# Attention output stage: the gate multiply moves from GpSimd to VectorE and is split from the norm multiply, with router logit evacuation reordered

A Trainium2 kernel in raw Bass, reviewed for correctness before it was run.

## The reference

~~~python
import numpy as np
import jax
import jax.numpy as jnp
def _softmax(x, axis=-1):
    return jax.nn.softmax(x, axis=axis)
def _gelu(x):
    return jax.nn.gelu(x, approximate=True)
def _silu(x):
    return jax.nn.silu(x)
def _sigmoid(x):
    return jax.nn.sigmoid(x)
def _layernorm(x, axis=-1, eps=1e-05):
    m = jnp.mean(x, axis=axis, keepdims=True)
    v = jnp.var(x, axis=axis, keepdims=True)
    return (x - m) / jnp.sqrt(v + eps)
def _scatter_add(tgt, idx, src, axis=0):
    return tgt.at[idx].add(src)
def _segment_sum(src, seg, n):
    return jax.ops.segment_sum(src, seg, n)
kernel_name = 'mk_adaln_d1_jaxref_r8_e18a4b'
def setup_inputs(seed: int=0):
    np.random.seed(seed)
    _w = jnp.asarray
    def _L0_attn_setup():
        import jax, jax.numpy as jnp
        import numpy as np
        B, L, HID = (2, 512, 256)
        H, D = (16, HID // 16)
        C = 64
        LOWR = 16
        GLN = 16.0
        EPS = 1e-05
        def _gla_forward(x, Wq, Wk, Wv, Wg1, Wg2, bg2, Wgate, norm_w, Wo):
            Bx, Lx, _ = x.shape
            NC = Lx // C
            scale = D ** (-0.5)
            def heads(y):
                return y.reshape(Bx, Lx, H, D).transpose(0, 2, 1, 3)
            q = heads(x @ Wq)
            k = heads(x @ Wk)
            v = heads(x @ Wv)
            gk = heads(jax.nn.log_sigmoid(x @ Wg1 @ Wg2 + bg2) / GLN)
            def chunked(y):
                return y.reshape(Bx, H, NC, C, D).transpose(2, 0, 1, 3, 4)
            qc, kc, vc = (chunked(q), chunked(k), chunked(v))
            Gc = jnp.cumsum(chunked(gk), axis=3)
            tril = jnp.tril(jnp.ones((C, C), bool))
            S0 = jnp.zeros((Bx, H, D, D), jnp.float32)
            def step(S, inp):
                Q, K, V, G = inp
                Gbase = G[:, :, 0]
                qg = Q * scale * jnp.exp(G)
                o_inter = jnp.einsum('bhld,bhdv->bhlv', qg, S)
                Qh = Q * jnp.exp(G - Gbase[:, :, None]) * scale
                Kh = K * jnp.exp(Gbase[:, :, None] - G)
                A = jnp.einsum('bhld,bhsd->bhls', Qh, Kh)
                A = jnp.where(tril, A, 0.0)
                o_intra = jnp.einsum('bhls,bhsv->bhlv', A, V)
                glast = G[:, :, -1]
                Ks = K * jnp.exp(glast[:, :, None] - G)
                S_new = S * jnp.exp(glast)[..., None] + jnp.einsum('bhld,bhlv->bhdv', Ks, V)
                return (S_new, o_inter + o_intra)
            S_final, o_chunks = jax.lax.scan(step, S0, (qc, kc, vc, Gc))
            o = o_chunks.transpose(1, 3, 0, 2, 4).reshape(Bx, Lx, H, D)
            o = o_chunks.transpose(1, 2, 0, 3, 4).reshape(Bx, H, Lx, D).transpose(0, 2, 1, 3)
            o = o * jax.lax.rsqrt(jnp.mean(o * o, axis=-1, keepdims=True) + EPS) * norm_w
            o = o.reshape(Bx, Lx, HID)
            g = x @ Wgate
            o = o * (g * jax.nn.sigmoid(g))
            return (o @ Wo, S_final)
        def _reference_tuple_inner(x, Wq, Wk, Wv, Wg1, Wg2, bg2, Wgate, norm_w, Wo):
            return _gla_forward(x, Wq, Wk, Wv, Wg1, Wg2, bg2, Wgate, norm_w, Wo)
        key = jax.random.key(seed)
        ks = jax.random.split(key, 10)
        s = lambda fan_in: 1.0 / np.sqrt(fan_in)
        return {'x': jax.random.normal(ks[0], (B, L, HID), jnp.float32), 'Wq': jax.random.normal(ks[1], (HID, HID), jnp.float32) * s(HID), 'Wk': jax.random.normal(ks[2], (HID, HID), jnp.float32) * s(HID), 'Wv': jax.random.normal(ks[3], (HID, HID), jnp.float32) * s(HID), 'Wg1': jax.random.normal(ks[4], (HID, LOWR), jnp.float32) * s(HID), 'Wg2': jax.random.normal(ks[5], (LOWR, HID), jnp.float32) * s(LOWR), 'bg2': jax.random.normal(ks[6], (HID,), jnp.float32) * 0.1, 'Wgate': jax.random.normal(ks[7], (HID, HID), jnp.float32) * s(HID), 'norm_w': jnp.ones((D,), jnp.float32), 'Wo': jax.random.normal(ks[8], (HID, HID), jnp.float32) * s(HID)}
    _L0_attn_in = _L0_attn_setup()
    def _L0_ffn_setup():
        import jax, jax.numpy as jnp
        import numpy as np
        B, T, C = (2, 128, 256)
        E, TOPK = (8, 2)
        F_MOE = 176
        F_SHARED = 704
        key = jax.random.key(seed)
        ks = jax.random.split(key, 9)
        s = 0.02
        return {'x': jax.random.normal(ks[0], (B, T, C), dtype=jnp.float32), 'gate_w': jax.random.normal(ks[1], (E, C), dtype=jnp.float32) * s, 'expert_fc1': jax.random.normal(ks[2], (E, F_MOE, C), dtype=jnp.float32) * s, 'expert_fc2': jax.random.normal(ks[3], (E, F_MOE, C), dtype=jnp.float32) * s, 'expert_proj': jax.random.normal(ks[4], (E, C, F_MOE), dtype=jnp.float32) * s, 'shared_fc1': jax.random.normal(ks[5], (F_SHARED, C), dtype=jnp.float32) * s, 'shared_fc2': jax.random.normal(ks[6], (F_SHARED, C), dtype=jnp.float32) * s, 'shared_proj': jax.random.normal(ks[7], (C, F_SHARED), dtype=jnp.float32) * s, 'shared_gate_w': jax.random.normal(ks[8], (1, C), dtype=jnp.float32) * s}
    _L0_ffn_in = _L0_ffn_setup()
    _L0_c = _w((lambda *s: np.random.randn(*s).astype(np.float32) * 0.05)(2, 256))
    _L0_wmod = _w((lambda *s: np.random.randn(*s).astype(np.float32) * 0.05)(256, 6 * 256) * 256 ** (-0.5))
    _d = {'L0_attn_x': _L0_attn_in['x'], 'L0_attn_Wq': _L0_attn_in['Wq'], 'L0_attn_Wk': _L0_attn_in['Wk'], 'L0_attn_Wv': _L0_attn_in['Wv'], 'L0_attn_Wg1': _L0_attn_in['Wg1'], 'L0_attn_Wg2': _L0_attn_in['Wg2'], 'L0_attn_bg2': _L0_attn_in['bg2'], 'L0_attn_Wgate': _L0_attn_in['Wgate'], 'L0_attn_norm_w': _L0_attn_in['norm_w'], 'L0_attn_Wo': _L0_attn_in['Wo'], 'L0_ffn_gate_w': _L0_ffn_in['gate_w'], 'L0_ffn_expert_fc1': _L0_ffn_in['expert_fc1'], 'L0_ffn_expert_fc2': _L0_ffn_in['expert_fc2'], 'L0_ffn_expert_proj': _L0_ffn_in['expert_proj'], 'L0_ffn_shared_fc1': _L0_ffn_in['shared_fc1'], 'L0_ffn_shared_fc2': _L0_ffn_in['shared_fc2'], 'L0_ffn_shared_proj': _L0_ffn_in['shared_proj'], 'L0_ffn_shared_gate_w': _L0_ffn_in['shared_gate_w'], 'L0_c': _L0_c, 'L0_wmod': _L0_wmod}
    _x0 = _d['L0_attn_x']
    _d['L0_attn_x'] = jax.random.normal(jax.random.fold_in(jax.random.key(seed), 1), (2, 1024, 256), dtype=_x0.dtype)
    del _x0
    return _d
def reference(L0_attn_x, L0_attn_Wq, L0_attn_Wk, L0_attn_Wv, L0_attn_Wg1, L0_attn_Wg2, L0_attn_bg2, L0_attn_Wgate, L0_attn_norm_w, L0_attn_Wo, L0_ffn_gate_w, L0_ffn_expert_fc1, L0_ffn_expert_fc2, L0_ffn_expert_proj, L0_ffn_shared_fc1, L0_ffn_shared_fc2, L0_ffn_shared_proj, L0_ffn_shared_gate_w, L0_c, L0_wmod):
    def _L0_attn_ref(x, Wq, Wk, Wv, Wg1, Wg2, bg2, Wgate, norm_w, Wo):
        import jax, jax.numpy as jnp
        import numpy as np
        B, L, HID = (2, 512, 256)
        H, D = (16, HID // 16)
        C = 64
        LOWR = 16
        GLN = 16.0
        EPS = 1e-05
        def _gla_forward(x, Wq, Wk, Wv, Wg1, Wg2, bg2, Wgate, norm_w, Wo):
            Bx, Lx, _ = x.shape
            NC = Lx // C
            scale = D ** (-0.5)
            def heads(y):
                return y.reshape(Bx, Lx, H, D).transpose(0, 2, 1, 3)
            q = heads(x @ Wq)
            k = heads(x @ Wk)
            v = heads(x @ Wv)
            gk = heads(jax.nn.log_sigmoid(x @ Wg1 @ Wg2 + bg2) / GLN)
            def chunked(y):
                return y.reshape(Bx, H, NC, C, D).transpose(2, 0, 1, 3, 4)
            qc, kc, vc = (chunked(q), chunked(k), chunked(v))
            Gc = jnp.cumsum(chunked(gk), axis=3)
            tril = jnp.tril(jnp.ones((C, C), bool))
            S0 = jnp.zeros((Bx, H, D, D), jnp.float32)
            def step(S, inp):
                Q, K, V, G = inp
                Gbase = G[:, :, 0]
                qg = Q * scale * jnp.exp(G)
                o_inter = jnp.einsum('bhld,bhdv->bhlv', qg, S)
                Qh = Q * jnp.exp(G - Gbase[:, :, None]) * scale
                Kh = K * jnp.exp(Gbase[:, :, None] - G)
                A = jnp.einsum('bhld,bhsd->bhls', Qh, Kh)
                A = jnp.where(tril, A, 0.0)
                o_intra = jnp.einsum('bhls,bhsv->bhlv', A, V)
                glast = G[:, :, -1]
                Ks = K * jnp.exp(glast[:, :, None] - G)
                S_new = S * jnp.exp(glast)[..., None] + jnp.einsum('bhld,bhlv->bhdv', Ks, V)
                return (S_new, o_inter + o_intra)
            S_final, o_chunks = jax.lax.scan(step, S0, (qc, kc, vc, Gc))
            o = o_chunks.transpose(1, 3, 0, 2, 4).reshape(Bx, Lx, H, D)
            o = o_chunks.transpose(1, 2, 0, 3, 4).reshape(Bx, H, Lx, D).transpose(0, 2, 1, 3)
            o = o * jax.lax.rsqrt(jnp.mean(o * o, axis=-1, keepdims=True) + EPS) * norm_w
            o = o.reshape(Bx, Lx, HID)
            g = x @ Wgate
            o = o * (g * jax.nn.sigmoid(g))
            return (o @ Wo, S_final)
        def _reference_tuple_inner(x, Wq, Wk, Wv, Wg1, Wg2, bg2, Wgate, norm_w, Wo):
            return _gla_forward(x, Wq, Wk, Wv, Wg1, Wg2, bg2, Wgate, norm_w, Wo)
        return _reference_tuple_inner(x, Wq, Wk, Wv, Wg1, Wg2, bg2, Wgate, norm_w, Wo)[0]
    def _L0_ffn_ref(x, gate_w, expert_fc1, expert_fc2, expert_proj, shared_fc1, shared_fc2, shared_proj, shared_gate_w):
        import jax, jax.numpy as jnp
        import numpy as np
        B, T, C = (2, 128, 256)
        E, TOPK = (8, 2)
        F_MOE = 176
        F_SHARED = 704
        b, t, c = x.shape
        xf = x.reshape(-1, c)
        n = xf.shape[0]
        router = xf @ gate_w.T
        probs = jax.nn.softmax(router.astype(jnp.float32), axis=1).astype(x.dtype)
        top_p, top_i = jax.lax.top_k(probs, TOPK)
        combine = jnp.zeros((n, E), dtype=x.dtype).at[jnp.arange(n)[:, None], top_i].set(top_p)
        h1 = jnp.einsum('nc,efc->enf', xf, expert_fc1)
        h2 = jnp.einsum('nc,efc->enf', xf, expert_fc2)
        h = jax.nn.silu(h1) * h2
        out_e = jnp.einsum('enf,ecf->enc', h, expert_proj)
        y = jnp.einsum('ne,enc->nc', combine, out_e)
        s1 = xf @ shared_fc1.T
        s2 = xf @ shared_fc2.T
        shared = jax.nn.silu(s1) * s2 @ shared_proj.T
        y = y + jax.nn.sigmoid(xf @ shared_gate_w.T) * shared
        return y.reshape(b, t, c)
    x = L0_attn_x
    mod = (_silu(L0_c) @ L0_wmod).reshape(L0_c.shape[0], 6, 1, -1)
    sa, ca, ga, sb, cb, gb = (mod[:, 0], mod[:, 1], mod[:, 2], mod[:, 3], mod[:, 4], mod[:, 5])
    ga = (2 * (ga >= 0) - 1) * jnp.maximum(jnp.abs(ga), 0.25)
    gb = (2 * (gb >= 0) - 1) * jnp.maximum(jnp.abs(gb), 0.25)
    h = _layernorm(x, axis=-1) * (1 + ca) + sa
    x = x + ga * _L0_attn_ref(h, L0_attn_Wq, L0_attn_Wk, L0_attn_Wv, L0_attn_Wg1, L0_attn_Wg2, L0_attn_bg2, L0_attn_Wgate, L0_attn_norm_w, L0_attn_Wo)
    h = _layernorm(x, axis=-1) * (1 + cb) + sb
    x = x + gb * _L0_ffn_ref(h, L0_ffn_gate_w, L0_ffn_expert_fc1, L0_ffn_expert_fc2, L0_ffn_expert_proj, L0_ffn_shared_fc1, L0_ffn_shared_fc2, L0_ffn_shared_proj, L0_ffn_shared_gate_w)
    return x
_drawn_inputs = setup_inputs
def setup_inputs(seed=0):
    import zlib
    import numpy as np
    out = dict(_drawn_inputs(seed))
    spreads = {'L0_attn_norm_w': (1.0, 0.2)}
    factors = {'L0_attn_Wg1': 3.544,
     'L0_attn_Wg2': 3.31,
     'L0_attn_bg2': 7.201,
     'L0_ffn_gate_w': 8.0,
     'L0_ffn_expert_fc1': 8.0,
     'L0_ffn_expert_fc2': 8.0,
     'L0_ffn_expert_proj': 8.0,
     'L0_ffn_shared_fc1': 8.0,
     'L0_ffn_shared_fc2': 8.0,
     'L0_ffn_shared_proj': 8.0,
     'L0_ffn_shared_gate_w': 8.0}
    for name, (base, spread) in spreads.items():
        noise = np.random.default_rng([zlib.crc32(name.encode()), seed]).standard_normal(out[name].shape)
        drawn = base * np.exp(spread * noise) if base else spread * noise
        out[name] = jnp.asarray(drawn.astype(out[name].dtype))
    for name, factor in factors.items():
        out[name] = (out[name] * factor).astype(out[name].dtype)
    return out
~~~

## The kernel before

This version passed the check below.

Parts that the change does not touch are left out, as marked.

~~~python
from contextlib import ExitStack
import concourse.bass as bass
from concourse import mybir
F32 = mybir.dt.float32
U32 = mybir.dt.uint32
I32 = mybir.dt.int32
ALU = mybir.AluOpType
ACT = mybir.ActivationFunctionType
AX_X = mybir.AxisListType.X
P = 128
BATCH, SEQ, HID = 2, 1024, 256
HEADS, HEAD = 16, 16
CHUNK = 64
LOWR = 16
GATE_NORM = 16.0
EPS = 1e-5
NE, TOPK, FE, FS = 8, 2, 176, 704
TOK = BATCH * SEQ
KC = HID // P
NTILE = TOK // P
BLK = 512
NBLK = TOK // BLK
BPB = SEQ // BLK
TPB = BLK // P
CPB = BLK // CHUNK
NPAIR = P // 32
FTS = (FS + P - 1) // P
ETILES = 39
ESLOTS = 40
EGRP = 8
EPAIRS = (ETILES + 1) // 2
# ... lines 32 to 34 left out
EPW = ODD0 + FE
XPAIRS = EGRP // 2
ESTRIDE = TOK + P
SPARE = ESLOTS - TOPK * TOK // P
XS_ROWS = NE * ESTRIDE + SPARE * P
NTH = NTILE // 2
HX = HID + 7
NOWHERE = 1 << 20
TRAIN = 8
X_TOK, X_W0, X_BATCH, X_TURN, X_DW, X_NONE, X_EXP = range(HID, HX)
NROUT = NE + 1
SCALE = HEAD ** -0.5
FTAIL = FS - (FTS - 1) * P
SH_F = [(f * P, min(P, FS - f * P)) for f in range(FTS)]
BANKS = {("G", 0): 0, ("G", 1): 1, ("V", 0): 0, ("HT", 0): 3, ("HT", 1): 1, ("K", 0): 1, ("RT", 0): 3, ("RX", 0): 3, ("K", 1): 0,
         ("Q", 0): 2, ("Q", 1): 0, ("V", 1): 1, ("KT", 0): 2, ("KT", 1): 3, ("XT", 0): 0, ("XT", 1): 1, ("WO", 0): 2,
         ("LR", 0): 3, ("WO", 1): 1, ("Z", 0): 2, ("Z", 1): 3}
MASK_ORDER = (2, 3, 0, 1)
FIRST_BANKS = {("V", 0): 4, ("K", 0): 5, ("K", 1): 2, ("Q", 0): 3}
TAIL_BANKS = {1: (3, 2), 2: (4, 5), 3: (0, 1), 4: (3, 2), 5: (4,)}
# ... lines 55 to 123 left out
SHARED_PARTS = [(kind, blk, i) for blk in range(NBLK - 1)
                for kind, n in (("U", FTS), ("D", 1)) for i in range(n)]
EARLY_UP = 1
SHARED_PARTS += [("U", NBLK - 1, f) for f in range(EARLY_UP)]
FILL_PLACES = [(4, "gates", 1), (4, "half", 1), (4, "second", 1), (4, "norm", 4), (4, "stats", 1), (4, "ln", 3),
               (4, "transposed", 2), (4, "top2", 1), (4, "scatter", len(SHARED_PARTS))]
FILL = {}
# ... lines 131 to 133 left out
UNITS = unit_order()
TURN = {key: n for n, (key, _) in enumerate(UNITS)}
BANK_OF = dict(UNITS)
LAST_IN_BANK = {key: next((k for k, w in reversed(UNITS[:n]) if w == at), None) for n, (key, at) in enumerate(UNITS)}
def free_dims(ap, dims):
    return bass.AP(ap.tensor, ap.offset, [list(ap.ap[0])] + [list(d) for d in dims])
def adaln_moe(nc, x, cT, wmod, wq, wk, wv, wg1, wg2, bg2, wgate, norm_w, wo,
              router, e_up, e_down, s_up, s_down, out):
    with ExitStack() as ctx:
        def sb(name, shape, dt=F32):
            return ctx.enter_context(nc.sbuf_tensor(name, shape, dt))
        def ps(name, shape):
            return ctx.enter_context(nc.psum_tensor(name, shape, F32))
        def sem(name):
            return ctx.enter_context(nc.semaphore(name))
        xs_dram = nc.dram_tensor("xs_sorted", (XS_ROWS, HX), F32, kind="Internal").ap()
        mod_dram = nc.dram_tensor("mod_rows", (BATCH, 4 * HID), F32, kind="Internal").ap()
        ys_dram = nc.dram_tensor("ys_tokens", (TOPK * TOK, HID), F32, kind="Internal").ap()
# ... lines 152 to 172 left out
        def part(n):
            taken[0] += n
            assert taken[0] <= 12288
            return arena[:, taken[0] - n:taken[0]]
        qeo = part(KC * BLK * 2).rearrange("p (g c h l) -> p g c h l", g=KC, c=CPB, h=2)
        kh = part(KC * BLK).rearrange("p (g n) -> p g n", g=KC)
# ... lines 179 to 202 left out
        tmask = sb("tmask", [P, KC, CPB, 32])
        sq = sb("sq", [P, 2, 512])
        yT = sb("yT", [P, KC, BLK])
        sg = sb("sg", [P, 2, KC, BLK])
        tmp = sb("tmp", [P, 2, HID])
        rows = sb("rows", [P, BATCH, 4, HID])
# ... lines 209 to 212 left out
        sgn, mag = tmp[:, 0, :], tmp[:, 1, :]
        csil_b = sg[:, 1, 0, 0:KC * 32].rearrange("p (k b n) -> p k b n", k=KC, b=BATCH)
        yflat = yT[:, :, :].rearrange("p k n -> p (k n)")
        mod_raw, mod_gain = yflat[:, 0:HID], yflat[:, HID:2 * HID]
        route = er_pos[:, :, :].rearrange("p k n -> p (k n)")
# ... lines 218 to 222 left out
        pprod = [route[:, i * BLK + 320:i * BLK + 384].rearrange("p (t e) -> p t e", t=NTH) for i in range(2)]
        tge = sg[:, 1, 0, 0:ESLOTS * NE].rearrange("p (i e) -> p i e", e=NE)
        tgap = sg[:, 1, 1, 0:ESLOTS * NE].rearrange("p (i e) -> p i e", e=NE)
        wq_sb, wk_sb, wv_sb, wgate_sb, wo_sb = (sb(n, [P, KC, HID]) for n in
                                                ("wq_sb", "wk_sb", "wv_sb", "wgate_sb", "wo_sb"))
# ... lines 228 to 280 left out
        goal_u = sb("goal_u", [P, ESLOTS], U32)
        row_step, row_gain = sq[:, 0, 0:HID], sq[:, 1, :].rearrange("p (a n) -> p a n", a=2)
        yout = er_pos[:, :, :].rearrange("p a (t c) -> p a t c", t=2)
        ld_x = [sem(f"ld_x{i}") for i in range(NBLK)]
        ld_c, ld_mod, ld_wg, ld_wgate, ld_wv, ld_wk, ld_wq, ld_wo, ld_rout, ld_sh, ld_ex = (
            sem(n) for n in ("ld_c", "ld_mod", "ld_wg", "ld_wgate", "ld_wv", "ld_wk", "ld_wq",
                             "ld_wo", "ld_rout", "ld_sh", "ld_ex"))
        xs_zero = sem("xs_zero")
        ones_ready = sem("ones_ready")
        const_pool, ident_ready, zero_ready, kv_full = sem("const_pool"), sem("ident_ready"), sem("zero_ready"), sem("kv_full")
        modf_ready, mod_stored, ld_rows = sem("modf_ready"), sem("mod_stored"), sem("ld_rows")
        unit_full, modr_full, nmr_ready, ld_modr = sem("unit_full"), sem("modr_full"), sem("nmr_ready"), sem("ld_modr")
        dve_step, act_step, pool_step = sem("dve_step"), sem("act_step"), sem("pool_step")
        csil_ready, csilb_ready, modc_ready, modr_ready, rows_ready = (
            sem(n) for n in ("csil_ready", "csilb_ready", "modc_ready", "modr_ready", "rows_ready"))
        ln_var, ln_rstd = [sem("ln1_var"), sem("ln2_var")], [sem("ln1_rstd"), sem("ln2_rstd")]
        xn_ready, ht_ready, tt_ready = sem("xn_ready"), sem("ht_ready"), sem("tt_ready")
        zabs_done, zmin_done, zln_done = sem("zabs_done"), sem("zmin_done"), sem("zln_done")
        r_ready, gbase_ready = sem("r_ready"), sem("gbase_ready")
        neg_ready, pos_ready, fac_ready = sem("neg_ready"), sem("pos_ready"), sem("fac_ready")
        sg_ready, v_ready, kh_ready, qeo_ready, qf_ready = (
            sem(n) for n in ("sg_ready", "v_ready", "kh_ready", "qeo_ready", "qf_ready"))
        ktok_ready, kvin_ready, state_ready, decay_ready, tst_ready = (
            sem(n) for n in ("ktok_ready", "kvin_ready", "state_ready", "decay_ready", "tst_ready"))
        at_full, atm_ready, set_used = (sem(n) for n in ("at_full", "atm_ready", "set_used"))
        ms_full = sem("ms_full")
        sq_ready, mln_done, rms_ready, m_ready, y_ready = (
            sem(n) for n in ("sq_ready", "mln_done", "rms_ready", "m_ready", "y_ready"))
        woev_done, x1_ready, h2tok_ready, h2T_ready = (
            sem(n) for n in ("woev_done", "x1_ready", "h2tok_ready", "h2T_ready"))
        logit_ready, sge_ready, sgate_ready = sem("logit_ready"), sem("sge_ready"), sem("sgate_ready")
        silu_done, hs_ready, shev_done = sem("silu_done"), sem("hs_ready"), sem("shev_done")
        picked_ready, rank_full, rank_read, dlog_ready, pexp_ready, posu_ready, texp_ready = (
            sem(n) for n in ("picked_ready", "rank_full", "rank_read", "dlog_ready", "pexp_ready", "posu_ready",
                             "texp_ready"))
        xs_ready, ld_xt, xt_full, xT_ready, up_full, esilu_done, h_ready = (
            sem("xs_ready"), [sem(f"ld_xt{i}") for i in range(XPAIRS)], sem("xt_full"), sem("xT_ready"),
            sem("up_full"), sem("esilu_done"), sem("h_ready"))
        hTp_full, hTe_ready, down_full, y_out, ys_stored = (
            sem("hTp_full"), sem("hTe_ready"), sem("down_full"), sem("y_out"), [sem(f"ys_st{i}") for i in range(4)])
        weights_ready, row_ready, end_ready = sem("weights_ready"), sem("row_ready"), sem("end_ready")
        gain_ready, sdn_scaled = sem("gain_ready"), sem("sdn_scaled")
        rt_ready = sem("rt_ready")
        goal_ready, texp1_ready, odd_ready = sem("goal_ready"), sem("texp1_ready"), sem("odd_ready")
        ld_y = [sem(f"ld_y{i}") for i in range(NBLK)]
        comb_done, out_stored = sem("comb_done"), [sem(f"out_stored{i}") for i in range(TPB)]
        def v_rows(s, t):
            return vpad_odd[:, t] if t < 2 and s % 2 else vpad[:, t]
        def released(key):
            kind, blk, j = key
            return {
                "MODC": [(modc_ready, 2)],
                "XT": [(ht_ready, 2 * blk + j + 1)],
                "LR": [(tt_ready, blk + 1)],
                "Z": [(zabs_done, 2 * blk + j + 1), (zmin_done, 2 * blk + j + 1)],
                "G": [(sg_ready, 2 * blk + j + 1)],
                "V": [(v_ready, 2 * blk + j + 1)],
                "K": [(kh_ready, 2 * blk + j + 1)],
# ... lines 339 to 349 left out
        def bank(key):
            return (work + at_ps[2:] + at_ps[:2])[BANK_OF[key]]
        def wait_unit(eng, key):
            eng.wait_ge(unit_full, TURN[key] + 1)
        class Steps:
            def __init__(self, eng, s):
                self.eng, self.s, self.n = eng, s, 0
            def did(self, ins):
                self.n += 1
                ins.then_inc(self.s, 1)
                return self.n
            def sync(self):
                self.eng.wait_ge(self.s, self.n)
        block = ctx.enter_context(nc.Block())
        @block.sync
        def _(sp):
# ... lines 366 to 404 left out
            for b in range(BATCH):
                sp.dma_start(rows[:, b, :, :].rearrange("p w n -> p (w n)"),
                             mod_dram[b:b + 1, :].broadcast_to([P, 4 * HID])).then_inc(ld_rows, 16)
            sp.wait_ge(set_used, 2 * NBLK)
            for e in range(NE):
                sp.dma_start(eup[:, e, :, :], e_up[e].rearrange("(k p) n -> p k n", p=P)).then_inc(ld_ex, 16)
# ... lines 411 to 453 left out
        def _(pool):
            g = nc.gpsimd
            steps = Steps(pool, pool_step)
            g.memset(ones[:, :], 1.0).then_inc(ones_ready, 1)
            g.memset(wg1_sb[:, :, :], 0.0).then_inc(zero_ready, 1)
# ... lines 459 to 492 left out
            steps.did(g.iota(iota_i[:, :], [[1, ESLOTS]], base=0, channel_multiplier=0))
            steps.did(g.iota(tok_i[:, :], [[P, NTILE]], base=-NOWHERE, channel_multiplier=1))
            steps.sync()
            steps.did(g.tensor_copy(h2tok[:, :, X_TOK], tok_i[:, :]))
            steps.did(g.memset(h2tok[:, :, X_TURN], float(TOK)))
            steps.did(g.memset(h2tok[:, :, X_NONE], 0.0))
            for b in range(BATCH):
                steps.did(g.memset(h2tok[:, b * (NTILE // BATCH):(b + 1) * (NTILE // BATCH), X_BATCH], float(b)))
            steps.sync()
            for j in range(NPAIR):
                q = slice(32 * j, 32 * j + 32)
                steps.did(g.tensor_scalar(pmask[q, :], bd16[q, 32 * j:32 * j + 32], float(HEAD), None, ALU.mult))
                steps.sync()
            g.tensor_scalar(qsel[:, :], pmask[:, :].rearrange("p (h v) -> p h v", v=HEAD)[:, :, 0], SCALE, None,
                            ALU.mult).then_inc(const_pool, 1)
            steps.did(g.memset(vpad_odd, 0.0))
            steps.sync()
            g.memset(vpad, 0.0).then_inc(zero_ready, 1)
            g.memset(atm, 0.0).then_inc(zero_ready, 1)
            steps.did(g.memset(decay[:, :, :, :], 0.0))
            steps.sync()
            def tokens_of_chunks(ap, e):
                return ap.rearrange("p g (t h l) -> p g t h l", t=TPB, h=2)[:, :, :, e, :]
            for s in range(NBLK + 1):
                def whole_queries(gr):
                    pool.wait_ge(qeo_ready, 4 * s + 2 * gr + 2)
                    g.tensor_tensor(qf[:, gr, :].rearrange("p (c l) -> p c l", c=CPB), qeo[:, gr, :, 0, :],
                                    qeo[:, gr, :, 1, :], ALU.add).then_inc(qf_ready, 1)
                if s < NBLK:
                    whole_queries(0)
                if s >= 1:
                    b = s - 1
                    for e in range(2):
                        pool.wait_ge(rms_ready, 2 * b + e + 1)
                        if e == 0:
                            pool.wait_ge(sg_ready, 2 * b + 2)
                        m = sq[:, e, :].rearrange("p (g t l) -> p g t l", g=KC, t=TPB)
                        g.tensor_tensor(m, m, tokens_of_chunks(sg[:, b % 2, :, :], e), ALU.mult).then_inc(m_ready, 1)
                if s < NBLK:
                    whole_queries(1)
                    pool.wait_ge(fac_ready, 2 * s + 2)
                    if s >= 1:
                        pool.wait_ge(state_ready, s)
                    k = steps.did(g.tensor_tensor(f_all[:, :, :], f_base[:, :, :], f_last[:, :, :], ALU.mult))
                    steps.sync()
                    for gr in range(KC):
                        g.tensor_copy(decay[:, gr, :, 1:CPB],
                                      f_all[:, gr, 1:CPB].unsqueeze(1).broadcast_to([P, 32, CPB - 1])).then_inc(decay_ready, 1)
                    steps.did(g.tensor_tensor(
                        tmask[:, :, :, :], f_base[:, :, :].unsqueeze(3).broadcast_to([P, KC, CPB, 32]),
                        free_dims(pmask[:, :], [[0, KC], [0, CPB], [1, 32]]), ALU.mult))
                    steps.sync()
                    pool.wait_ge(state_ready, s + 1)
                    first = 1 if s % BPB == 0 else 0
                    ins = g.tensor_tensor(
                        tst[:, :, 1:CPB, :], state[:, s % 2, :, :, 0:CPB - 1].rearrange("p g v c -> p g c v"),
                        tmask[:, :, 1:CPB, :], ALU.mult)
                    if not first:
                        steps.did(ins)
                        steps.sync()
                        ins = g.tensor_tensor(tst[:, :, 0, :], state[:, 1 - s % 2, :, :, CPB - 1],
                                              tmask[:, :, 0, :], ALU.mult)
                    ins.then_inc(tst_ready, 1)
                    pool.wait_ge(tst_ready, s + 1)
            g.memset(zero_row, 0.0).then_inc(zero_ready, 1)
            for hf in range(2):
                pool.wait_ge(posu_ready, hf + 1)
                pool.wait_ge(weights_ready, hf + 1)
                pool.wait_ge(h2tok_ready, NBLK // 2 * (hf + 1))
                for n in range(TOPK * NTH):
                    k, t = n // NTH, hf * NTH + n % NTH
                    sent = hf * TOPK * NTH + n
                    if sent and sent % TRAIN == 0:
                        pool.wait_ge(xs_ready, 16 * sent)
                    g.indirect_dma_start(out=xs_dram, out_offset=bass.IndirectOffsetOnAxis(ap=pos_u[:, k, t:t + 1], axis=0),
                                         in_=h2tok[:, t, :], in_offset=None).then_inc(xs_ready, 16)
            pool.wait_ge(texp1_ready, 1)
            def goals(q):
                slot = q % XPAIRS
                pool.wait_ge(ld_xt[slot], 32 * (q // XPAIRS + 1))
                if q >= XPAIRS:
                    pool.wait_ge(y_out, 2 * (q - XPAIRS) + 2)
                for u in range(2):
                    steps.did(g.tensor_scalar(second[:, slot, u:u + 1], xt[:, slot, u, X_EXP:X_EXP + 1],
# ... lines 577 to 581 left out
                g.tensor_tensor(goal[:, slot, :, :], turned[:, slot, :, :], xt[:, slot, :, X_TOK:X_BATCH + 1],
                                ALU.add).then_inc(goal_ready, 2)
                pool.wait_ge(goal_ready, 2 * q + 2)
                steps.did(g.tensor_scalar(goal_u[:, 2 * q:2 * q + 2], goal[:, slot, :, 0], float(NOWHERE), None, ALU.add))
                steps.sync()
            def put_rows(q):
                for u in range(min(2, ETILES - 2 * q)):
                    i = 2 * q + u
                    pool.wait_ge(y_out, i + 1)
                    g.indirect_dma_start(out=ys_dram, out_offset=bass.IndirectOffsetOnAxis(ap=goal_u[:, i:i + 1], axis=0),
                                         in_=yout[:, q % 2, u, :], in_offset=None, bounds_check=TOPK * TOK - 1,
                                         oob_is_err=False).then_inc(ys_stored[i % 4], 16)
# ... lines 594 to 599 left out
        def hidden(u):
            return esil[:, (u // 2) % 2, (u % 2) * ODD0:(u % 2) * ODD0 + FE]
        def silu_up(act, a, blk, f):
            m = SH_F[f][1]
            if blk >= 1 and f == 0:
                wait_unit(act, ("SD", blk - 1, 1))
            wait_unit(act, ("SA", blk, f))
            if f < FTS - 1:
                a.activation(hs[0:m, f, :], bank(("SA", blk, f))[0:m, :], ACT.Silu).then_inc(silu_done, 1)
                return
            for jj in range(2):
                ins = a.activation(hs[jj * m:(jj + 1) * m, f, 0:BLK // 2],
# ... lines 612 to 614 left out
        def _(act):
# ... lines 616 to 631 left out
            def evac_mod_rows():
                act.wait_ge(modr_full, 1)
                a.activation(mod_raw, o_ps[0][:, 0:HID], ACT.Copy).then_inc(modr_ready, 1)
            def fill(s, place, part=slice(None)):
                for kind, blk, f in FILL.get((s, place), ())[part]:
# ... lines 637 to 685 left out
            def gate_neg(s, gr):
                act.wait_ge(r_ready, 2 * s + gr + 1)
                if s >= 1 and gr == 0:
                    act.wait_ge(qeo_ready, 4 * s)
                a.activation(er_neg[:, gr, :], gk[:, gr, :], ACT.Exp, scale=-1.0 / GATE_NORM).then_inc(neg_ready, 1)
# ... lines 691 to 699 left out
            def out_squares(b):
                act.wait_ge(set_used, 2 * b + 2)
                for e in range(2):
                    if b >= 1:
                        act.wait_ge(y_ready, 2 * b)
                    a.activation(sq[:, e, :], o_ps[e][:, :], ACT.Square).then_inc(sq_ready, 1)
            def out_rms(b):
                for e in range(2):
                    act.wait_ge(ms_full, 2 * b + e + 1)
                    a.activation(sq[:, e, :], at_ps[e][:, :], ACT.Ln, bias=eps_c[:, 0:1]).then_inc(mln_done, 1)
                for e in range(2):
                    act.wait_ge(mln_done, 2 * b + e + 1)
                    a.activation(sq[:, e, :], sq[:, e, :], ACT.Exp, scale=-0.5).then_inc(rms_ready, 1)
            def weight_exps(hf):
                tl = slice(hf * NTH, (hf + 1) * NTH)
                act.wait_ge(dlog_ready, 2 * hf + 2)
                steps.did(a.activation(dlog[hf], dlog[hf], ACT.Exp))
                steps.did(a.activation(pw[:, tl, :], dtop[:, tl, :], ACT.Exp))
                steps.sync()
                a.activation(dtop[:, tl, :], dtop[:, tl, :], ACT.Copy).then_inc(pexp_ready, 1)
            act.wait_ge(modc_ready, 2)
            evac_xT(0)
            evac_low_rank(0)
            z_abs(0)
            for s in range(NBLK + 1):
                b, h = s - 1, s - 2
                if s < NBLK:
                    softplus(s)
                else:
                    rstd_of(1, h + 1, h)
                silu_tables()
                if s < NBLK:
                    if s >= 2:
                        act.wait_ge(m_ready, 2 * (s - 1))
                    for gr in range(KC):
                        wait_unit(act, ("G", s, gr))
                        a.activation(sg[:, s % 2, gr, :], bank(("G", s, gr))[:, :], ACT.Silu).then_inc(sg_ready, 1)
                fill(s, "gates")
                fills = [place for place in ("half", "second") if FILL.get((s, place))]
                if not fills:
                    exp_ln_tables()
                if s < NBLK:
                    if h >= 0:
                        rstd_of(1, h + 1, h)
                    if b < 0:
                        act.wait_ge(zero_ready, 5)
                    evac_v(s, 0)
                    gate_neg(s, 0)
                    gate_neg(s, 1)
                    if b >= 0:
                        out_squares(b)
                    if h >= 0:
                        evac_h2T(h, (0,))
                    gate_exps(s)
                else:
# ... lines 755 to 761 left out
                if s + 1 < NBLK:
                    rstd_of(0, s + 2, 0)
                if h >= 0 and s < NBLK:
                    evac_h2T(h, (1,))
                if b >= 0:
                    out_rms(b)
                if h >= 0 and s < NBLK:
                    evac_router(h)
                if s + 1 < NBLK:
# ... lines 771 to 822 left out
            def group(i0, q0, tiles=EGRP, first=False, last=False):
                act.load(ereg, texp_u[0:1, bass.ds(i0, EGRP)])
                e = [act.snap(r, min_val=0, max_val=NE - 1) for r in ereg]
                for u in range(tiles):
                    expert_silu(i0 + u, u)
                    if u % 2:
                        if first and u < 4:
                            copy_odd_rows(u // 2, e[u])
                        else:
                            odd_rows(q0 + u // 2, u // 2, e[u])
                    if not (last and u + 2 >= tiles):
                        evac_rows(i0 + u + 2, u)
            group(0, 0, first=True)
# ... lines 836 to 919 left out
        def _(dve):
# ... lines 921 to 971 left out
            def mult_up(blk, f):
                m = SH_F[f][1]
                dve.wait_ge(silu_done, FTS * blk + f + 1)
                if f < FTS - 1:
                    wait_unit(dve, ("SB", blk, f))
                    v.tensor_tensor(hs[:, f, :], bank(("SB", blk, f))[:, :], hs[:, f, :], ALU.mult).then_inc(hs_ready, 1)
                    return
                for jj in range(2):
                    h = hs[jj * m:(jj + 1) * m, f, 0:BLK // 2]
# ... lines 981 to 1014 left out
            def fill(s, place, part=slice(None)):
                for kind, blk, i in FILL.get((s, place), ())[part]:
                    if kind == "U":
                        mult_up(blk, i)
                    else:
                        add_down(blk, 0)
                        add_down(blk, 1)
            def evac_logits(b):
                tl = slice(b * TPB, (b + 1) * TPB)
                wait_unit(dve, ("RX", b, 0))
# ... lines 1025 to 1054 left out
                v.tensor_copy(gbase[:, gr, :], starts).then_inc(gbase_ready, 1)
                dve.wait_ge(gbase_ready, 2 * s + gr + 1)
                steps.did(v.memset(starts, 0.0))
                steps.sync()
                v.tensor_tensor_scan(gk[:, gr, :], resets[:, :], gk[:, gr, :], 0.0,
                                     ALU.mult, ALU.add).then_inc(r_ready, 1)
            def mask_scores(n):
                if n >= 2:
                    dve.wait_ge(set_used, n - 1)
                for j in MASK_ORDER:
                    dve.wait_ge(at_full, NPAIR * n + j + 1)
                    v.copy_predicated(atm[:, n % 2, j, :], causal[:, :, :].bitcast(U32).rearrange("p r l -> p (r l)"),
                                      at_ps[j][:, :]).then_inc(atm_ready, 1)
            def h2_rows(b):
                ln_rows(1, b + 1, xn2, b * TPB, None)
                steps.sync()
                ht = h2tok[:, b * TPB:(b + 1) * TPB, 0:HID]
                bc = [rows[:, b // BPB, w, :].unsqueeze(1).broadcast_to([P, TPB, HID]) for w in (CB1, SB_)]
                steps.did(v.tensor_tensor(xn2[:, :, :], xn2[:, :, :], bc[0], ALU.mult))
                steps.sync()
                v.tensor_tensor(ht, xn2[:, :, :], bc[1], ALU.add).then_inc(h2tok_ready, 1)
            def gated_out(b):
                if b == 0:
                    dve.wait_ge(ld_rows, 16 * BATCH)
                for e in range(2):
                    dve.wait_ge(m_ready, 2 * b + e + 1)
                    ov = o_ps[e][:, :].rearrange("p (g t l) -> p g t l", g=KC, t=TPB)
                    yv = yT[:, :, :].rearrange("p g (t h l) -> p g t h l", t=TPB, h=2)[:, :, :, e, :]
                    v.tensor_tensor(yv, ov, sq[:, e, :].rearrange("p (g t l) -> p g t l", g=KC, t=TPB),
                                    ALU.mult).then_inc(y_ready, 1)
            def add_out(b, jj):
                wait_unit(dve, ("WO", b, jj))
                steps.sync()
                ga2 = rows[:, b // BPB, GA, :].unsqueeze(1).broadcast_to([P, 2, HID])
                v.tensor_tensor(tmp[:, :, :], bank(("WO", b, jj))[:, :].rearrange("p (t c) -> p t c", t=2), ga2,
                                ALU.mult).then_inc(woev_done, 1)
                dve.wait_ge(woev_done, 2 * b + jj + 1)
                xv = x_sb[:, b * TPB + 2 * jj:b * TPB + 2 * jj + 2, :]
                steps.did(v.tensor_tensor(xv, xv, tmp[:, :, :], ALU.add))
                steps.sync()
            def next_state(s):
                dve.wait_ge(fac_ready, 2 * s + 2)
                if s >= 1:
                    steps.sync()
                kv_v = kv_in[:, :, :, :].rearrange("p g v (t h) -> p g t h v", h=2)
                for e in range(2):
                    dve.wait_ge(kv_full, 2 * s + e + 1)
                    fl = f_last[:, :, :].rearrange("p g (t h) -> p g t h", h=2)[:, :, :, e]
                    v.tensor_tensor(kv_v[:, :, :, e, :], at_ps[e][:, 0:256].rearrange("p (g t v) -> p g t v", g=KC, t=TPB),
                                    fl.unsqueeze(3).broadcast_to([P, KC, TPB, 32]), ALU.mult).then_inc(kvin_ready, 1)
# ... lines 1105 to 1120 left out
            for s in range(NBLK + 1):
# ... lines 1122 to 1139 left out
                    steps.did(v.tensor_scalar(ebase[:, :], iota_f[:, 0:NE], float(ESTRIDE), None, ALU.mult))
                    pick_experts(dve, v, steps, 0)
                fill(s, "second")
                if s < NBLK:
                    log_gate(s, 1)
                if h >= 0 and s == NBLK:
                    evac_logits(h)
                    top_two(h)
                    wait_unit(dve, ("RK", 0, 0))
                    copy_ranks(dve, v, 0, bank(("RK", 0, 0)))
                if s == NBLK:
                    positions(dve, v, steps, 0)
                    token_weights(dve, v, steps, 0)
                if s + 1 < NBLK:
                    dve.wait_ge(ld_x[s + 1], 16)
                    ln_stats(0, (s + 1) * TPB)
                if s < NBLK:
                    for gr in range(KC):
                        wait_unit(dve, ("K", s, gr))
                        dve.wait_ge(neg_ready, 2 * s + gr + 1)
                        v.tensor_tensor(kh[:, gr, :], bank(("K", s, gr))[:, :], er_neg[:, gr, :], ALU.mult).then_inc(kh_ready, 1)
                fill(s, "norm", slice(0, -1))
                if s + 1 < NBLK:
                    dve.wait_ge(ln_rstd[0], s + 2)
                    v.scalar_tensor_tensor(out=nmr[:, 0, :], in0=mv[:, 0, :, 0], scalar=-1.0, in1=rstd[:, 0, :],
                                           op0=ALU.mult, op1=ALU.mult).then_inc(nmr_ready, 1)
                if s < NBLK:
                    for gr in range(KC):
                        wait_unit(dve, ("Q", s, gr))
                        dve.wait_ge(pos_ready, 2 * s + gr + 1)
                        for h_ in range(2):
                            v.scalar_tensor_tensor(
                                out=qeo[:, gr, :, h_, :], in0=bank(("Q", s, gr))[:, :].rearrange("p (c l) -> p c l", c=CPB),
                                scalar=qsel[:, h_:h_ + 1], in1=er_pos[:, gr, :].rearrange("p (c l) -> p c l", c=CPB),
                                op0=ALU.mult, op1=ALU.mult).then_inc(qeo_ready, 1)
                if h >= 0 and s < NBLK:
                    evac_logits(h)
                if s == NBLK:
                    sgate_of(h)
                if b >= 0:
                    gated_out(b)
                    if h >= 0 and s < NBLK:
                        top_two(h)
                        sgate_of(h)
                    fill(s, "norm", slice(-1, None))
                    add_out(b, 0)
                else:
                    finish_mod_rows()
                if s < NBLK:
                    next_state(s)
                if s + 1 < NBLK:
                    z_min(s + 1)
                if b >= 0:
                    add_out(b, 1)
                else:
                    scale_wo()
            ln_stats(1, (NBLK - 1) * TPB)
            fill(NBLK, "stats")
            h2_rows(NBLK - 1)
            fill(NBLK, "ln")
            fill(NBLK, "transposed")
            evac_logits(NBLK - 1)
            top_two(NBLK - 1)
            sgate_of(NBLK - 1)
# ... lines 1204 to 1214 left out
            def evac_hT(q, w):
                dve.wait_ge(hTp_full, q + 1)
                v.tensor_copy(hTe[:, w % 2, :], o_ps[w % 2][:, 0:3 * P]).then_inc(hTe_ready, 1)
            def row_gains(i, u):
                if not isinstance(i, int) or i:
# ... lines 1220 to 1234 left out
            def group(i0, q0, tiles=EGRP, first=False):
                for u in range(0, tiles, 2):
# ... lines 1237 to 1242 left out
                    for t in range(2):
# ... lines 1244 to 1246 left out
                        elif not first:
                            y_slot_free(i0 - EGRP, EGRP - 2 + t)
                            evac_y(i0 - EGRP, q0 - XPAIRS, EGRP - 2 + t)
            dve.wait_ge(y_ready, 2 * NBLK)
            steps.did(v.tensor_tensor(row_step, rows[:, 1, GB, :], rows[:, 0, GB, :], ALU.subtract))
            steps.sync()
# ... lines 1253 to 1280 left out
        def shared_up(pe, t_, begin, blk, f, kinds=("SA", "SB")):
            if blk == 0 and f == 0:
                pe.wait_ge(ld_sh, 16 * (2 * KC + 3))
            f0, m = SH_F[f]
            if f == FTS - 1:
# ... lines 1286 to 1289 left out
                ins.then_inc(unit_full, 1)
                return
            for kind in kinds:
                w = ("SA", "SB").index(kind)
# ... lines 1294 to 1298 left out
        def shared_down(pe, t_, begin, blk, between=lambda: None):
# ... lines 1300 to 1303 left out
            for jj in range(2):
                o.append(begin(("SD", blk, jj)))
                for t in range(2):
                    tk = slice((2 * jj + t) * P, (2 * jj + t + 1) * P)
                    for f in range(FTS - 1):
                        t_.matmul(o[jj][:, t * HID:(t + 1) * HID], hs[:, f, tk], sdn_sb[:, f, :],
                                  start=(t == 0 and f == 0), stop=False, skip_group_check=True)
                if blk == NBLK - 1:
                    pe.wait_ge(hs_ready, FTS * NBLK)
# ... lines 1313 to 1326 left out
        def _(pe):
# ... lines 1328 to 1404 left out
            def from_chunk(b, n):
                pe.wait_ge(atm_ready, NPAIR * (n + 1))
                for tl in range(2):
                    t = 2 * (n % 2) + tl
                    for gr in range(KC):
                        for h in range(2):
                            q = (tl * KC + gr) * P + h * CHUNK
                            for e in range(2):
                                ks = slice(CHUNK * e, CHUNK * (e + 1))
                                for j in range(NPAIR):
                                    ins = t_.matmul(o_ps[e][32 * j:32 * j + 32, o_reg(gr, t)],
                                                    v_rows(b, t)[ks, gr * NPAIR + j, 32 * h:32 * h + 32],
                                                    atm[ks, n % 2, j, q:q + CHUNK],
                                                    start=False, stop=(h == 1), skip_group_check=True)
                ins.then_inc(set_used, 1)
            def fill(s, place, part=slice(None)):
                for kind, blk, i in FILL.get((s, place), ())[part]:
# ... lines 1422 to 1480 left out
            def mean_squares(b):
                for e in range(2):
                    pe.wait_ge(sq_ready, 2 * b + e + 1)
                    t_.matmul(at_ps[e][:, :], bd16[:, :], sq[:, e, :], start=True, stop=True).then_inc(ms_full, 1)
            def key_rows(s):
                for gr in range(KC):
# ... lines 1487 to 1491 left out
            def project_out(b, jj):
                if b == 0:
                    pe.wait_ge(rows_ready, 1)
                pe.wait_ge(y_ready, 2 * b + 2)
                o = begin(("WO", b, jj))
                for t in range(2):
# ... lines 1498 to 1502 left out
            def key_values(s, e):
                if e == 0:
                    pe.wait_ge(ktok_ready, 2 * s + 2)
                    pe.wait_ge(v_ready, 2 * s + 2)
                    if s >= 1:
                        pe.wait_ge(mln_done, 2 * s)
                ks = slice(CHUNK * e, CHUNK * (e + 1))
                for gr in range(KC):
# ... lines 1511 to 1530 left out
            for s in range(NBLK + 1):
# ... lines 1532 to 1545 left out
                if b >= 0:
                    pe.wait_ge(qf_ready, 2 * b + 2)
                    pe.wait_ge(tst_ready, b + 1)
                    if b >= 1:
                        pe.wait_ge(y_ready, 2 * b)
                    else:
                        pe.wait_ge(modr_ready, 1)
# ... lines 1553 to 1701 left out
            fill(NBLK, "scatter", slice(-EARLY_UP - 1, -EARLY_UP))
            pe.wait_ge(mln_done, 2 * NBLK)
            pe.wait_ge(rank_read, 4)
            rows_T(0, 0)
# ... lines 1706 to 1721 left out
def kernel(**inputs):
# ... lines 1723 to 1741 left out
    for name, a in arrays.items():
        a = np.ascontiguousarray(a)
        data[f"in_{name}"] = a
        args[name] = nc.dram_tensor(f"in_{name}", a.shape, mybir.dt.from_np(a.dtype), kind="ExternalInput").ap()
    out = nc.dram_tensor("out_rows", (TOK, HID), F32, kind="ExternalOutput").ap()
# ... lines 1747 to 1750 left out
~~~

## The change

The change takes the gate multiply off GpSimd. VectorE now multiplies the attention output in `o_ps` by the silu gate `sg` into `yT` as soon as the block's chunks are complete (`gated_out`), while ScalarE is still working on the RMS factor. A second VectorE pass, `normed_out`, multiplies `yT` in place by the factor in `sq`. `m_ready` becomes `og_ready`, which also frees the gate buffer for ScalarE, and `evac_logits` moves behind `normed_out` so that the projection can start sooner.

~~~diff
--- before.py
+++ after.py
@@ -303,10 +303,10 @@
         ktok_ready, kvin_ready, state_ready, decay_ready, tst_ready = (
             sem(n) for n in ("ktok_ready", "kvin_ready", "state_ready", "decay_ready", "tst_ready"))
         at_full, atm_ready, set_used = (sem(n) for n in ("at_full", "atm_ready", "set_used"))
         ms_full = sem("ms_full")
-        sq_ready, mln_done, rms_ready, m_ready, y_ready = (
-            sem(n) for n in ("sq_ready", "mln_done", "rms_ready", "m_ready", "y_ready"))
+        sq_ready, mln_done, rms_ready, og_ready, y_ready = (
+            sem(n) for n in ("sq_ready", "mln_done", "rms_ready", "og_ready", "y_ready"))
         woev_done, x1_ready, h2tok_ready, h2T_ready = (
             sem(n) for n in ("woev_done", "x1_ready", "h2tok_ready", "h2T_ready"))
         logit_ready, sge_ready, sgate_ready = sem("logit_ready"), sem("sge_ready"), sem("sgate_ready")
         silu_done, hs_ready, shev_done = sem("silu_done"), sem("hs_ready"), sem("shev_done")
@@ -510,27 +510,16 @@
             g.memset(vpad, 0.0).then_inc(zero_ready, 1)
             g.memset(atm, 0.0).then_inc(zero_ready, 1)
             steps.did(g.memset(decay[:, :, :, :], 0.0))
             steps.sync()
-            def tokens_of_chunks(ap, e):
-                return ap.rearrange("p g (t h l) -> p g t h l", t=TPB, h=2)[:, :, :, e, :]
             for s in range(NBLK + 1):
                 def whole_queries(gr):
                     pool.wait_ge(qeo_ready, 4 * s + 2 * gr + 2)
                     g.tensor_tensor(qf[:, gr, :].rearrange("p (c l) -> p c l", c=CPB), qeo[:, gr, :, 0, :],
                                     qeo[:, gr, :, 1, :], ALU.add).then_inc(qf_ready, 1)
                 if s < NBLK:
-                    whole_queries(0)
-                if s >= 1:
-                    b = s - 1
-                    for e in range(2):
-                        pool.wait_ge(rms_ready, 2 * b + e + 1)
-                        if e == 0:
-                            pool.wait_ge(sg_ready, 2 * b + 2)
-                        m = sq[:, e, :].rearrange("p (g t l) -> p g t l", g=KC, t=TPB)
-                        g.tensor_tensor(m, m, tokens_of_chunks(sg[:, b % 2, :, :], e), ALU.mult).then_inc(m_ready, 1)
-                if s < NBLK:
-                    whole_queries(1)
+                    for gr in range(KC):
+                        whole_queries(gr)
                     pool.wait_ge(fac_ready, 2 * s + 2)
                     if s >= 1:
                         pool.wait_ge(state_ready, s)
                     k = steps.did(g.tensor_tensor(f_all[:, :, :], f_base[:, :, :], f_last[:, :, :], ALU.mult))
@@ -729,9 +718,9 @@
                     rstd_of(1, h + 1, h)
                 silu_tables()
                 if s < NBLK:
                     if s >= 2:
-                        act.wait_ge(m_ready, 2 * (s - 1))
+                        act.wait_ge(og_ready, 2 * (s - 1))
                     for gr in range(KC):
                         wait_unit(act, ("G", s, gr))
                         a.activation(sg[:, s % 2, gr, :], bank(("G", s, gr))[:, :], ACT.Silu).then_inc(sg_ready, 1)
                 fill(s, "gates")
@@ -1072,16 +1061,25 @@
                 bc = [rows[:, b // BPB, w, :].unsqueeze(1).broadcast_to([P, TPB, HID]) for w in (CB1, SB_)]
                 steps.did(v.tensor_tensor(xn2[:, :, :], xn2[:, :, :], bc[0], ALU.mult))
                 steps.sync()
                 v.tensor_tensor(ht, xn2[:, :, :], bc[1], ALU.add).then_inc(h2tok_ready, 1)
+            def tokens_of_chunks(ap, e):
+                return ap.rearrange("p g (t h l) -> p g t h l", t=TPB, h=2)[:, :, :, e, :]
+            def y_half(e):
+                return tokens_of_chunks(yT[:, :, :], e)
             def gated_out(b):
+                dve.wait_ge(set_used, 2 * b + 2)
+                dve.wait_ge(sg_ready, 2 * b + 2)
+                for e in range(2):
+                    v.tensor_tensor(y_half(e), o_ps[e][:, :].rearrange("p (g t l) -> p g t l", g=KC, t=TPB),
+                                    tokens_of_chunks(sg[:, b % 2, :, :], e), ALU.mult).then_inc(og_ready, 1)
+            def normed_out(b):
                 if b == 0:
                     dve.wait_ge(ld_rows, 16 * BATCH)
                 for e in range(2):
-                    dve.wait_ge(m_ready, 2 * b + e + 1)
-                    ov = o_ps[e][:, :].rearrange("p (g t l) -> p g t l", g=KC, t=TPB)
-                    yv = yT[:, :, :].rearrange("p g (t h l) -> p g t h l", t=TPB, h=2)[:, :, :, e, :]
-                    v.tensor_tensor(yv, ov, sq[:, e, :].rearrange("p (g t l) -> p g t l", g=KC, t=TPB),
+                    dve.wait_ge(og_ready, 2 * b + e + 1)
+                    dve.wait_ge(rms_ready, 2 * b + e + 1)
+                    v.tensor_tensor(y_half(e), y_half(e), sq[:, e, :].rearrange("p (g t l) -> p g t l", g=KC, t=TPB),
                                     ALU.mult).then_inc(y_ready, 1)
             def add_out(b, jj):
                 wait_unit(dve, ("WO", b, jj))
                 steps.sync()
@@ -1157,8 +1155,10 @@
                     for gr in range(KC):
                         wait_unit(dve, ("K", s, gr))
                         dve.wait_ge(neg_ready, 2 * s + gr + 1)
                         v.tensor_tensor(kh[:, gr, :], bank(("K", s, gr))[:, :], er_neg[:, gr, :], ALU.mult).then_inc(kh_ready, 1)
+                if b >= 0:
+                    gated_out(b)
                 fill(s, "norm", slice(0, -1))
                 if s + 1 < NBLK:
                     dve.wait_ge(ln_rstd[0], s + 2)
                     v.scalar_tensor_tensor(out=nmr[:, 0, :], in0=mv[:, 0, :, 0], scalar=-1.0, in1=rstd[:, 0, :],
@@ -1171,15 +1171,14 @@
                             v.scalar_tensor_tensor(
                                 out=qeo[:, gr, :, h_, :], in0=bank(("Q", s, gr))[:, :].rearrange("p (c l) -> p c l", c=CPB),
                                 scalar=qsel[:, h_:h_ + 1], in1=er_pos[:, gr, :].rearrange("p (c l) -> p c l", c=CPB),
                                 op0=ALU.mult, op1=ALU.mult).then_inc(qeo_ready, 1)
-                if h >= 0 and s < NBLK:
-                    evac_logits(h)
                 if s == NBLK:
                     sgate_of(h)
                 if b >= 0:
-                    gated_out(b)
+                    normed_out(b)
                     if h >= 0 and s < NBLK:
+                        evac_logits(h)
                         top_two(h)
                         sgate_of(h)
                     fill(s, "norm", slice(-1, None))
                     add_out(b, 0)
~~~

## The check

The check is the build for the chip, then a run in the instruction-level simulator with its race detector on. The run must end, and the outputs must be finite and agree with the reference within bounds. The ways it can end:

A. it passes
B. a data race: two accesses to the same memory (SBUF, PSUM or DRAM) that nothing orders, a PSUM bank conflict among them
C. a semaphore race: a wait that different increments can meet, or an increment or clear that is not ordered with a wait and can change what the wait sees
D. deadlock or hang: instructions wait on each other for ever, whether the build finds the cycle, the simulator stops, or the run times out
E. NaN or inf turns up in an output or on the way
F. wrong values: finite, but they differ from the reference by more than the check allows
G. a read of memory that was never written or still holds another tile's data, or an access out of bounds
H. the build refuses the kernel: no space, an operand or instruction that the hardware rules do not allow, or a check of the builder such as low-precision accumulation
I. the chip stops the program with an error

## The review, before the run

**Least trusted: the first write of `yT` (b = 0).** `yT` also holds the modulation rows: `mod_raw, mod_gain = yflat[:, 0:HID], yflat[:, HID:2*HID]`. ScalarE writes `mod_raw` and VectorE finishes the rows in trip 0. The names `modf_ready`, `mod_stored` and `ld_rows` point to a DMA from there to `mod_dram`, followed by the visible broadcast load into `rows`, which raises `ld_rows`.

The old `gated_out(0)` ran `dve.wait_ge(ld_rows, 16 * BATCH)` before it touched `yT`. That wait protected the later use of `rows`, and it also proved that the store out of `yT` had finished.

The wait now sits in `normed_out`, but `gated_out(0)` already writes all of `yT` earlier in trip 1. Its own waits are `set_used >= 2` and `sg_ready >= 2`:
- `set_used` comes from PE, which has `modr_ready` as a visible link to the modulation rows. That covers ScalarE's read of `o_ps[0]`, not the DMA's read of `yT`.
- `sg_ready` comes from ScalarE's silu and says nothing about the store.
- On the sync queue the `rows` loads are followed directly by the wait for `set_used`, 8. No later load could carry the order to VectorE in time.

The store's read and the VectorE write are therefore unordered. Being far apart in time does not order them. The store itself is in omitted lines, so its source is inferred from the names and the aliasing.

**Second doubt: PSUM banks `o_ps[0]` and `o_ps[1]`.** ScalarE's `out_squares(b)` waits on `set_used` 2b+2 and reads both. `gated_out(b)` waits on the same value and reads both, with no `sq_ready` wait. Previously VectorE came after `m_ready`, hence after the squares. The Trainium skill's PSUM page counts a ScalarE read against a VectorE read of one bank and quadrant as a collision. `released` for "Z" lists both `zabs_done` and `zmin_done`, so the simulator may tolerate two readers.

**Third doubt: `zero_row`.** GpSimd's trip s = 4 is now empty, so `g.memset(zero_row, 0.0)` no longer follows `rms_ready` 8. If that view shares memory with anything PE reads in trip 4, the order is lost. Its definition is omitted.

**Checked and sound:**
- `yT` for b >= 1: `add_out(b-1, 1)` waited for the WO unit, so PE has finished reading.
- `yT` from `gated_out` to `normed_out`: `og_ready` 2b+e+1, raised only by VectorE, in order.
- `sg`: ScalarE at trip s waits for `og_ready` 2(s-1), which is blocks 0 to s-2. Slot s%2 last held block s-2.
- `sq`: `out_squares(b)` waits for `y_ready` 2b, now raised by `normed_out`, the last reader. Ln waits for `ms_full`.
- `o_ps` reuse: PE waits for `y_ready` 2b, which implies both VectorE passes and the squares.
- `qf` and `tst`: GpSimd lost its `rms_ready` wait. `qeo_ready` still follows `pos_ready`, which follows `out_squares` and so `set_used` 2b+2.
- Deadlock, trips 1 to 3: ScalarE waits for `set_used` 2b+2 before `gate_exps`, so PE reaches that count without the Q evacuation that VectorE now does after `gated_out`.
- Deadlock at s = 4 rests on PE finishing the chunks before its "norm" fill, which the place's name suggests.
- `evac_logits`: `normed_out` needs the mean squares and `out_rms`. ScalarE runs `out_rms(b)` before `evac_router(h)`, so the move adds no cycle. `evac_logits` directly followed by `top_two` already occurs in the last trip.
- Operands and numerics: one PSUM input per instruction, matching shapes, and (o·g)·r instead of o·(g·r). The squares still use the raw `o_ps`.

Chances: A 14%, B 75%, C 2%, D 4%, E 1%, F 2%, G 1%, H 1%, I 0%.

Forecast: B

## The result

The version failed with a data race.

~~~text
PsumBankConflict: PSUM bank conflict (core 0): DVE READ(o_even) and the earlier Activation READ(o_even) both use PSUM bank 6, partitions 0-31, and nothing orders them: the earlier instruction is Activation instruction #45 and engine DVE is only synchronized with Activation instructions through #44. Two engines may not access one 2048-byte PSUM bank within the same 32-partition quadrant at the same time, reads included and whether or not their bytes overlap (here partitions 0-127 on Activation and 0-127 on DVE): the bank is one single-ported RAM per partition and the hardware does not arbitrate. On trn2 the NEFF runs to completion and NRT reports TRAINIUM_NC_ERROR_TYPE_PSUM_COLLISION (NRT_EXEC_COMPLETED_WITH_ERR, code 1004), a colliding read can return corrupted data and a colliding Activation or DVE write is mostly dropped; measured for every pairing of a PE write, an Activation read or write and a DVE read or write in one block, clean across quadrants and across banks. Order the two with a semaphore wait, or put them on different banks. (neuron-cc's scheduler fences such pairs, in a pass concourse does not run; Tile serializes the accesses to each PSUM bank.)
Prior Instruction I-1063 : ACT Activation wait:S[set_used]>=2 out=[dt.float32@sq_set:[[1024, 128], [1, 512]]] in=[dt.float32@o_even_set:[[512, 128], [1, 512]], 0, 1, 0] func=ActivationFunctionType.Square  update:S[sq_ready]++1
Current Instruction I-1808 : DVE TensorTensor wait:S[sg_ready]>=2 out=[dt.float32@yT_set:[[1024, 128], [128, 8], [1, 64]]] in=[dt.float32@o_even_set:[[512, 128], [1, 512]], dt.float32@sg_set:[[2048, 128], [128, 8], [1, 64]]] op=AluOpType.mult  update:S[og_ready]++1
~~~

## The repair

A later version passed the same check. Against the failing version:

~~~diff
--- before.py
+++ after.py
@@ -1061,21 +1061,23 @@
                 bc = [rows[:, b // BPB, w, :].unsqueeze(1).broadcast_to([P, TPB, HID]) for w in (CB1, SB_)]
                 steps.did(v.tensor_tensor(xn2[:, :, :], xn2[:, :, :], bc[0], ALU.mult))
                 steps.sync()
                 v.tensor_tensor(ht, xn2[:, :, :], bc[1], ALU.add).then_inc(h2tok_ready, 1)
             def tokens_of_chunks(ap, e):
                 return ap.rearrange("p g (t h l) -> p g t h l", t=TPB, h=2)[:, :, :, e, :]
             def y_half(e):
                 return tokens_of_chunks(yT[:, :, :], e)
             def gated_out(b):
-                dve.wait_ge(set_used, 2 * b + 2)
+                if b == 0:
+                    dve.wait_ge(mod_stored, 16 * 4 * BATCH)
                 dve.wait_ge(sg_ready, 2 * b + 2)
                 for e in range(2):
+                    dve.wait_ge(sq_ready, 2 * b + e + 1)
                     v.tensor_tensor(y_half(e), o_ps[e][:, :].rearrange("p (g t l) -> p g t l", g=KC, t=TPB),
                                     tokens_of_chunks(sg[:, b % 2, :, :], e), ALU.mult).then_inc(og_ready, 1)
             def normed_out(b):
                 if b == 0:
                     dve.wait_ge(ld_rows, 16 * BATCH)
                 for e in range(2):
                     dve.wait_ge(og_ready, 2 * b + e + 1)
                     dve.wait_ge(rms_ready, 2 * b + e + 1)
                     v.tensor_tensor(y_half(e), y_half(e), sq[:, e, :].rearrange("p (g t l) -> p g t l", g=KC, t=TPB),
~~~

## Why

**The fault.** Two engines read the same PSUM bank and nothing orders them. In the failing version `gated_out` begins:

- `dve.wait_ge(set_used, 2 * b + 2)`
- `dve.wait_ge(sg_ready, 2 * b + 2)`

It then multiplies `o_ps[e]` by the gate. ScalarE's `out_squares` begins with `act.wait_ge(set_used, 2 * b + 2)` and runs `a.activation(sq[:, e, :], o_ps[e][:, :], ACT.Square)`. Both sides wait for PE to finish the block. Neither waits for the other.

**The message.** The square carries `wait:S[set_used]>=2` and the multiply carries `wait:S[sg_ready]>=2`. Since 2b + 2 = 2 gives b = 0, this is trip s = 1, at e = 0, where both read `o_even` in bank 6.

The checker knows VectorE to be ordered after ScalarE instruction #44, while the square is #45. The code order fits this. ScalarE runs `gate_neg(s, 0)`, `gate_neg(s, 1)` and then `out_squares(b)`. VectorE, just before `gated_out`, waits in the K loop for `neg_ready` 2·1 + 1 + 1 = 4, which `gate_neg(1, 1)` raises. So its knowledge of ScalarE ends one instruction short of the square. `sg_ready` 2 adds nothing, because block 0's silu runs in trip 0.

**Why the earlier version was ordered.** Its VectorE read waited for `m_ready` 2b+e+1. GpSimd raised that after `rms_ready`, and ScalarE raised `rms_ready` after `mln_done`. The `Ln` waits for `ms_full`, and PE's `mean_squares` waits for `sq_ready` 2b+e+1. The square therefore came first through a chain of waits. Moving the multiply ahead of the RMS factor cut that chain. The same hole exists at e = 1 and, by the waits shown, in blocks 1 and 2; block 3's trip is partly in lines left out. The message reports one case.

**The repair.** The line that cures it is `dve.wait_ge(sq_ready, 2 * b + e + 1)` inside the loop. `out_squares` raises `sq_ready` once per half, so the count 2b+e+1 means that square e of block b has completed. This is a real order between the two reads.

It also makes `dve.wait_ge(set_used, 2 * b + 2)` redundant, because the squares themselves wait for that value. Removing that line cures nothing and costs nothing. In the other direction, `out_squares(b + 1)` waits for `y_ready` 2b + 2, which `normed_out(b)` raises after `gated_out(b)`. The next square therefore cannot overtake this read.

**The other added line.** `dve.wait_ge(mod_stored, 16 * 4 * BATCH)` at b = 0 has nothing to do with the reported conflict. 16·4·2 = 128 is the semaphore count that eight DMAs reach at 16 each.

It fits a separate hazard. `yT` also serves as `mod_raw` and `mod_gain`, the old `ld_rows` wait stood before the first output write to `yT`, and the change left that wait behind in `normed_out`. The DMA that raises `mod_stored` is in lines left out. Whether the checker would have reported a race there with only the `sq_ready` wait added is not settled (not run).

## On a chip

The fault can do harm on a chip. The Trainium skill's PSUM page says that a ScalarE read and a VectorE read of one bank and quadrant at the same time raise `PSUM_COLLISION`, with status 1004 and mostly wrong data for the readers. Both instructions here are freed by the same PE progress, but no chip run is shown, so how often they would overlap is open.

## The review in hindsight

The forecast letter was right, but the place given the least trust was not the one reported. The review put the first write of `yT` first and the bank conflict second.

The second doubt was exact. It names ScalarE's `out_squares(b)` and VectorE's `gated_out(b)`, the shared `set_used` count, and the missing `sq_ready` wait. It was then discounted with "`released` for "Z" lists both `zabs_done` and `zmin_done`, so the simulator may tolerate two readers."

That inference does not hold. By its name and content, the list gives the counts to wait for before the bank is reused, one per reader. It says nothing about whether the two readers are ordered with each other. The rule cited in the sentence before it already covered reads against reads, and the `neg_ready` count in the K loop shows that VectorE's order stops just before the square.

The `yT` doubt was not idle, since the repair adds a `mod_stored` wait for b = 0. No run shows that it would have failed by itself.

## What to carry to other kernels

When a PSUM reader moves to an earlier place or another engine, list every other engine that reads or writes the same bank in that interval and find a wait between each pair. Two consumers that wait for the same producer count are not ordered with each other by that wait. The Trainium skill's PSUM page counts read against read as a collision, so "both only read" closes nothing. A wait removed or left behind in the move may have carried such an order through a chain, so trace what it implied.
